# A change to a kernel

A Trainium2 kernel in raw Bass. Each change is traced through the code before it is run; then its result is given, and at the end why.

## The inputs

The reference program's inputs, by name, type and shape:

~~~text
x: float32 [4, 512, 512]
itok_BxS_13_99985: int32 [4, 512]
ctx_2048: float32 [4, 512, 512]
L0_attn_Wq: float32 [512, 512]
L0_attn_Wk: float32 [512, 512]
L0_attn_Wv: float32 [512, 512]
L0_attn_Wo: float32 [512, 512]
L0_ffn_w_gate: float32 [512, 2048]
L0_ffn_w_up: float32 [512, 2048]
L0_ffn_w_down: float32 [2048, 512]
~~~

## The kernel

This version passes the check below. Parts that the changes do not touch are left out, as marked.

~~~python
from contextlib import ExitStack
import concourse.bass as bass
from concourse import mybir
F32 = mybir.dt.float32
F32R = mybir.dt.float32r
BF16 = mybir.dt.bfloat16
F16 = mybir.dt.float16
I32 = mybir.dt.int32
ALU = mybir.AluOpType
ACT = mybir.ActivationFunctionType
AX = mybir.AxisListType
P = 128
HEADS = 16
EPS = 1e-5
NEG = -3.0e38
def wait_apart(eng, passed, waits):
    for sem, value in waits:
        eng.wait_ge(sem, value)
    eng.sem_inc(passed, 1)
def matmul3(pe, out, a, b, steps, first=0, last=None):
    chain = [(k, i, j) for k in range(steps) for i, j in ((0, 0), (0, 1), (1, 0))]
    last = len(chain) if last is None else last
    for n in range(first, last):
# ... lines 24 to 29 stand in the diff
    HD = D // HEADS
    SLOTS = P // HD
    HPT = P // HD
# ... lines 33 to 39 stand in the diff
        def sb(name, shape, dt):
# ... lines 41 to 49 stand in the diff
        v_rest = [sb(f"v_rest{i}", [P, D], F32) for i in range(2)]
        v_tail = sb("v_tail", [P, NB - 1, D], F32)
        probs = [sb(f"probs{i}", [P, T], F32) for i in range(RS_)]
# ... lines 53 to 61 stand in the diff
        rsum = sb("rsum", [P, NB, HEADS], F32)
        c_up = sb("c_up", [P, NB, HEADS], F32)
        n_up = sb("n_up", [P, NB, HEADS], F32)
        den = sb("den", [P, NB, HEADS], F32)
        den2 = sb("den2", [P, NB, HEADS], F32)
        rinv = sb("rinv", [P, NB, HEADS], F32)
        z = [sb(f"z{i}", [P, D], F32) for i in range(2)]
        x1 = [sb(f"x1_{i}", [P, D], F32) for i in range(2)]
        idx = sb("idx", [P, NB], I32)
        s_sc = [sem(f"s_sc{i}") for i in range(2)]
        s_idx = sem("s_idx")
# ... lines 73 to 78 stand in the diff
        s_xh = sem("s_xh")
        s_xl = sem("s_xl")
        s_xres = sem("s_xres")
        s_vp = sem("s_vp")
        s_v0 = sem("s_v0")
        s_vr = sem("s_vr")
        s_v1 = sem("s_v1")
        s_v2 = sem("s_v2")
        s_sf = sem("s_sf")
        s_sfe = sem("s_sfe")
        s_pj = sem("s_pj")
        s_pjh = sem("s_pjh")
        s_pjl = sem("s_pjl")
        s_dw = sem("s_dw")
        s_st = [sem("s_stq"), sem("s_stk")]
        s_S = sem("s_S")
        s_mx = sem("s_mx")
        s_nm = sem("s_nm")
        s_e = sem("s_e")
        s_T = sem("s_T")
        s_hi = sem("s_hi")
        s_lo = sem("s_lo")
# ... lines 101 to 108 stand in the diff
        s_wo = sem("s_wo")
# ... lines 110 to 133 stand in the diff
                    pool.indirect_dma_start(sorted_rows, bass.IndirectOffsetOnAxis(idx[:, r:r + 1], 0),
# ... lines 135 to 173 stand in the diff
                if last == 3 * KT:
                    ins.then_inc(s_pj, 1)
            def scores(b, u):
                m, h, r = units[u]
# ... lines 178 to 202 stand in the diff
                for n, (j, half, part) in enumerate(chain):
# ... lines 204 to 251 stand in the diff
            def split_proj(b, g):
                side = g % 2
                act.wait_ge(s_pj, b * 2 * NM + g + 1)
                act.wait_ge(s_dw, b * 2 * NM * 32 + max(g - 1, 0) * 32)
                act.activation(qk_hl[side][0][:, :], PJ[:, :], ACT.Copy,
                               scale=(scale if side == 0 else 1.0)).then_inc(s_pjh, 1)
            def exps(b, u):
                m, h, r = units[u]
                c = m * HPT + h
# ... lines 261 to 303 stand in the diff
            def split_proj(b, g):
                side = g % 2
                dve.wait_ge(s_pjh, b * 2 * NM + g + 1)
                dve.scalar_tensor_tensor(out=qk_hl[side][1][:, :], in0=PJ[:, :],
                                         scalar=(scale if side == 0 else 1.0),
                                         in1=qk_hl[side][0][:, :].bitcast(F32), op0=ALU.mult,
                                         op1=ALU.subtract).then_inc(s_pjl, 1)
            def maxima(b, u):
# ... lines 312 to 318 stand in the diff
                if r < NB - 1:
                    dve.tensor_scalar(nmax[:, r, c:c + 1], smax[:, r, c:c + 1], 0.0, -1.0, ALU.max,
                                      ALU.mult).then_inc(s_nm, 1)
                else:
                    dve.tensor_scalar(nmax[:, r, c:c + 1], smax[:, r, c:c + 1], -1.0, None,
                                      ALU.mult).then_inc(s_nm, 1)
# ... lines 325 to 407 stand in the diff
        sb = lambda n, shape: ctx.enter_context(nc.sbuf_tensor(f"{name}_{n}", shape, F32))
        self.stats = sb("stats", [P, ring, 6])
        self.mv = sb("mv", [P, ring, 2])
        self.var = sb("var", [P, ring, 1])
        self.r = sb("r", [P, ring, 1])
        self.half = sb("half", [P, 1])
        self.s_half = ctx.enter_context(nc.semaphore(f"{name}_s_half"))
        self.s_passed = [ctx.enter_context(nc.semaphore(f"{name}_s_passed{i}")) for i in range(2)]
        self.s_st = ctx.enter_context(nc.semaphore(f"{name}_s_stats"))
        self.s_mv = ctx.enter_context(nc.semaphore(f"{name}_s_mv"))
        self.s_ve = ctx.enter_context(nc.semaphore(f"{name}_s_ve"))
        self.s_r = ctx.enter_context(nc.semaphore(f"{name}_s_r"))
# ... lines 420 to 429 stand in the diff
    def rstd(self, pool, n, i):
        wait_apart(pool, self.s_passed[1], [(self.s_mv, n + 1)])
        pool.tensor_scalar(self.var[:, i, :], self.mv[:, i, 1:2], EPS, None, ALU.add).then_inc(self.s_ve, 1)
        pool.wait_ge(self.s_ve, n + 1)
        pool.tensor_tensor(self.r[:, i, :], self.var[:, i, :], self.half[:, :], ALU.pow).then_inc(self.s_r, 1)
def setup(nc, w_dram, w_split, ident, D):
    KT = D // P
    wh, wl = w_split
    n_w = len(w_dram)
    with ExitStack() as ctx:
        raw = [ctx.enter_context(nc.sbuf_tensor(f"w_raw{i}", [P, KT, D], F32)) for i in range(n_w)]
        s_w = [ctx.enter_context(nc.semaphore(f"s_w{i}")) for i in range(n_w)]
        s_id = ctx.enter_context(nc.semaphore("s_id"))
        s_wh = ctx.enter_context(nc.semaphore("s_wh"))
# ... lines 444 to 449 left out
        def _(pool):
            pool.memset(ident[:, :], 0.0).then_inc(s_id, 1)
            pool.wait_ge(s_id, 1)
            pool.affine_select(out=ident[:, :], in_=ident[:, :], compare_op=ALU.not_equal, fill=1.0, base=0,
                               pattern=[[-1, P]], channel_multiplier=1).then_inc(s_id, 1)
        @block.scalar
        def _(act):
            for i in range(n_w):
                act.wait_ge(s_w[i], 16)
                act.activation(wh[i][:, :, :], raw[i][:, :, :], ACT.Copy).then_inc(s_wh, 1)
        @block.vector
        def _(dve):
            for i in range(n_w):
                dve.wait_ge(s_wh, i + 1)
                dve.tensor_tensor(wl[i][:, :, :], raw[i][:, :, :], wh[i][:, :, :].bitcast(F32), ALU.subtract)
def route(nc, tok_dram, idx_all, tile_expert, sorted_rows, N, E, VOCAB, D):
# ... lines 466 to 468 left out
    with ExitStack() as ctx:
        def sb(name, shape, dt=F32):
            return ctx.enter_context(nc.sbuf_tensor(name, shape, dt))
# ... lines 472 to 476 left out
        before = sb("before", [P, P], BF16)
# ... lines 478 to 497 left out
        s_c = ctx.enter_context(nc.semaphore("s_rc"))
# ... lines 499 to 504 left out
        def _(sp):
            sp.dma_start(tok[:, :], tok_dram).then_inc(s_tok, 16)
            sp.wait_ge(s_c, 1)
            with sp.Fori(0, NS) as t:
# ... lines 509 to 511 left out
        def _(pool):
            pool.memset(zero[:, :], 0.0).then_inc(s_c, 1)
            pool.memset(ones[:, :], 1.0).then_inc(s_c, 1)
            pool.memset(before[:, :], 1.0).then_inc(s_c, 1)
            pool.iota(tile_i[:, :], [[P, NS]], base=0, channel_multiplier=0).then_inc(s_c, 1)
            pool.wait_ge(s_c, 4)
            pool.affine_select(out=before[:, :], in_=before[:, :], compare_op=ALU.is_gt, fill=0.0, base=0,
                               pattern=[[1, P]], channel_multiplier=-1).then_inc(s_c, 1)
        @block.tensor
        def _(pe):
            pe.wait_ge(s_c, 5)
# ... lines 523 to 528 left out
        def _(dve):
            count = [0]
            def step(ins):
                count[0] += 1
                ins.then_inc(s_v, 1)
                dve.wait_ge(s_v, count[0])
# ... lines 535 to 540 left out
            step(dve.tensor_tensor(onehot[:, :, :], ge[:, 0:E, :], ge[:, 1:E + 1, :], ALU.subtract))
            step(dve.tensor_copy(onehot_bf[:, :, :], onehot[:, :, :]))
            while count[0] < N_ONEHOT:
                step(dve.memset(run[count[0] % 2][:, :, :], 0.0))
# ... lines 545 to 548 left out
            while shift < NT:
                step(dve.tensor_tensor(run[1 - i][:, :, NT:], run[i][:, :, NT:],
                                       run[i][:, :, NT - shift:2 * NT - shift], ALU.add))
                shift, i = 2 * shift, 1 - i
            step(dve.tensor_tensor(rank[:, :, :], run[i][:, :, NT:], total[:, :, :], ALU.subtract))
            step(dve.tensor_tensor(at[:, :, :], inside[:, :, :], rank[:, :, :], ALU.add))
            step(dve.tensor_scalar(n_pad[:, :], run[i][:, :, 2 * NT - 1], float(P - 1), None, ALU.add))
# ... lines 556 to 559 left out
            for e in range(1, E):
                step(dve.tensor_tensor(base[:, e:e + 1], base[:, e - 1:e], rows_f[:, e - 1:e], ALU.add))
            step(dve.tensor_tensor(at2[:, :, :], at[:, :, :], base[:, :].unsqueeze(2).broadcast_to([P, E, NT]),
                                   ALU.add))
            step(dve.tensor_tensor(at[:, :, :], at2[:, :, :], onehot[:, :, :], ALU.mult))
            step(dve.tensor_reduce(pos[:, :], at[:, :, :].rearrange("p e t -> p t e"), AX.X, ALU.add))
# ... lines 566 to 569 left out
            step(dve.tensor_reduce(expert_f[:, :], past[:, :, :].rearrange("p e t -> p t e"), AX.X, ALU.add))
            step(dve.tensor_copy(tile_expert[:, :], expert_f[:, :]))
def experts(nc, big, ident, tile_expert, ctx_t, sorted_rows, out_rows, N, E, D):
    KT = D // P
    NS = N // P + E - 1
    m_hl = [b[:, 0:E * KT * D].rearrange("p (e k n) -> p e k n", e=E, k=KT) for b in big]
    src = sorted_rows.rearrange("(t p) d -> t p d", p=P)
    dst = out_rows.rearrange("(t p) d -> t p d", p=P)
    with ExitStack() as ctx:
        def sb(name, shape, dt=F32):
            return ctx.enter_context(nc.sbuf_tensor(name, shape, dt))
        def sem(name):
            return ctx.enter_context(nc.semaphore(name))
        raw = [sb(f"m_raw{i}", [P, KT, D]) for i in range(2)]
        rows = [sb(f"rows{i}", [P, D]) for i in range(2)]
        xt = [[sb(f"xt_{h}{i}", [P, KT, P], F32R) for i in range(2)] for h in ("hi", "lo")]
        sg = [sb(f"sg{i}", [P, D]) for i in range(2)]
        gu = [sb(f"gu{i}", [P, D]) for i in range(2)]
        gt = [[sb(f"gt_{h}{i}", [P, KT, P], F32R) for i in range(2)] for h in ("hi", "lo")]
        y = [sb(f"y{i}", [P, D]) for i in range(2)]
        bank = [ctx.enter_context(nc.psum_tensor(f"e_bank{i}", [P, 512], F32)) for i in range(8)]
        XB, UB, GB, YB = bank[0:2], bank[2:4], bank[4:6], bank[6:8]
# ... lines 592 to 594 left out
        s_xT, s_xh, s_xl = sem("s_xT"), sem("s_xTh"), sem("s_xTl")
# ... lines 596 to 635 left out
        def _(pe):
            def x_transposes(n, i):
                pe.wait_ge(s_rows[i], (n - i) * 8 + 16)
                pe.wait_ge(s_xl, n - 1 if not isinstance(n, int) or n > 1 else 0)
                for k in range(KT):
                    ins = pe.transpose(XB[i][:, k * P:(k + 1) * P], rows[i][:, k * P:(k + 1) * P], ident[:, :])
                ins.then_inc(s_xT, 1)
            def gu_transposes(n, i):
# ... lines 644 to 646 left out
                for k in range(KT):
                    ins = pe.transpose(GB[i][:, k * P:(k + 1) * P], gu[i][:, k * P:(k + 1) * P], ident[:, :])
                ins.then_inc(s_gT, 1)
# ... lines 650 to 653 left out
            def step(n, i, where):
                pe.wait_ge(s_ml, E)
                pe.wait_ge(s_xl, n + 1)
# ... lines 657 to 674 left out
        def _(act):
            for e in range(E):
                act.wait_ge(s_raw[e % 2], 16 * (e // 2 + 1))
                act.activation(m_hl[0][:, e, :, :], raw[e % 2][:, :, :], ACT.Copy).then_inc(s_mh, 1)
            def x_hi(n, i):
# ... lines 680 to 682 left out
                act.activation(xt[0][i][:, :, :].rearrange("p k t -> p (k t)"), XB[i][:, :],
                               ACT.Copy).then_inc(s_xh, 1)
            def step(n, i, where):
# ... lines 686 to 696 left out
                act.activation(gt[0][i][:, :, :].rearrange("p k t -> p (k t)"), GB[i][:, :],
                               ACT.Copy).then_inc(s_gh, 1)
# ... lines 699 to 707 left out
        def _(dve):
# ... lines 709 to 712 left out
            def lo(dst_hl, banks, i, s_in, s_out, n):
                dve.wait_ge(s_in, n + 1)
                dve.tensor_tensor(dst_hl[1][i][:, :, :].rearrange("p k t -> p (k t)"), banks[i][:, :],
                                  dst_hl[0][i][:, :, :].rearrange("p k t -> p (k t)").bitcast(F32),
                                  ALU.subtract).then_inc(s_out, 1)
# ... lines 718 to 727 left out
def norm_and_turn(nc, big, x2, ident, idx_all, x1_rows, expert_rows, N, D):
    KT = D // P
    NT = N // P
    G = 4
    xt = [b[:, 0:KT * N].rearrange("p (k n) -> p k n", k=KT) for b in big]
    with ExitStack() as ctx:
        def sb(name, shape, dt=F32):
            return ctx.enter_context(nc.sbuf_tensor(name, shape, dt))
        def sem(name):
            return ctx.enter_context(nc.semaphore(name))
        x1 = [sb(f"x1r{i}", [P, D]) for i in range(G)]
# ... lines 739 to 742 left out
        ln = LayerNorm(nc, ctx, "ln2", D)
        bank = [ctx.enter_context(nc.psum_tensor(f"n_bank{i}", [P, 512], F32)) for i in range(4)]
        s_x1 = [sem(f"s_x1r{i}") for i in range(G)]
        s_yg = [sem(f"s_yg{i}") for i in range(G)]
        s_idx, s_x2 = sem("s_idx2"), sem("s_x2")
        s_z = [sem(f"s_z2_{i}") for i in range(G)]
# ... lines 749 to 773 left out
        def _(dve):
            def lo(c, r):
                dve.wait_ge(s_th, c * G + r + 1)
                t = xt[1][:, :, bass.ds((c * G + r) * P, P)]
                h = xt[0][:, :, bass.ds((c * G + r) * P, P)].bitcast(F32)
                dve.tensor_tensor(t, bank[r][:, :].rearrange("p (k t) -> p k t", k=KT), h,
                                  ALU.subtract).then_inc(s_tl[r], 1)
# ... lines 781 to 792 left out
        def _(pe):
            with pe.Fori(0, NT // G) as c:
                for r in range(G):
                    pe.wait_ge(s_x2, c * G + r + 1)
                    pe.wait_ge(s_tl[r], c)
                    for k in range(KT):
                        ins = pe.transpose(bank[r][:, k * P:(k + 1) * P],
# ... lines 800 to 810 left out
def ffn(nc, big, x2, gate, up, down, out_rows, N, D, I):
    KT = D // P
    J = 4
    TW = 512
    RW = TW // P
    CH = J * P
# ... lines 817 to 822 left out
    with ExitStack() as ctx:
        def sb(name, shape, dt=F32):
            return ctx.enter_context(nc.sbuf_tensor(name, shape, dt))
        def sem(name):
            return ctx.enter_context(nc.semaphore(name))
        w_raw = [sb(f"fw_raw{i}", [P, D]) for i in range(RING)]
        wg = [sb(f"wg_{h}", [P, J, KT, P], F32R) for h in ("hi", "lo")]
        wu = [sb(f"wu_{h}", [P, J, KT, P], F32R) for h in ("hi", "lo")]
        wd = [sb(f"wd_{h}", [P, J, D], F32R) for h in ("hi", "lo")]
# ... lines 832 to 836 left out
        hs = [sb(f"hs_{x}", [P, J, TW], F32R) for x in ("hi", "lo")]
        ln = LayerNorm(nc, ctx, "ln3", D)
        bank = [ctx.enter_context(nc.psum_tensor(f"f_bank{i}", [P, 512], F32)) for i in range(8)]
        GB, UB, YB = bank[0:2], bank[2:4], bank[4:8]
# ... lines 841 to 845 left out
        s_x3, s_out = sem("s_x3"), sem("s_fout")
# ... lines 847 to 965 left out
        def _(dve):
# ... lines 967 to 993 left out
            def choose(c, r):
# ... lines 995 to 1007 left out
                for j, (op, least) in enumerate(((ALU.is_ge, 1.5), (ALU.is_ge, 0.5), (ALU.is_le, 0.5),
                                                 (ALU.is_le, 1.5))):
                    ins = dve.scalar_tensor_tensor(out=hr[:, j, :], in0=wins[:, j, :], scalar=least,
# ... lines 1011 to 1057 left out
def build(nc, x, x_t, tok, ctx_t, wq, wk, wv, wo, gate, up, down, out):
    B, T, D = x.shape
    N = B * T
    E = ctx_t.shape[0]
    I = down.shape[0]
    VOCAB = 25000
    KT = D // P
# ... lines 1065 to 1071 left out
    with ExitStack() as ctx:
        def sb(name, shape, dt):
            return ctx.enter_context(nc.sbuf_tensor(name, shape, dt))
        ident = sb("ident", [P, P], F32)
# ... lines 1076 to 1078 left out
        with ExitStack() as wctx:
            w_split = [[wctx.enter_context(nc.sbuf_tensor(f"w{n}_{h}", [P, KT, D], F32R)) for n in "qkvo"]
# ... lines 1081 to 1085 left out
        big = [sb(f"big_{h}", [P, max(E * KT * D, KT * N)], F32R) for h in ("hi", "lo")]
# ... lines 1087 to 1122 left out
~~~

## The check

Each version is built for the chip and then run in the instruction-level simulator with its race detector on. The run must end, and the outputs must be finite and agree with the reference within bounds. A version can fail by a data race, a semaphore race, a deadlock, NaN or inf, wrong values, a read of memory that it has not written, or a refusal by the build. The simulator fills memory that was never written with NaN and refuses most reads of bytes that still belong to an earlier tile.

## Change 1, to the kernel above

~~~diff
--- before.py
+++ after.py
@@ -24,6 +24,7 @@
         k, i, j = chain[n]
         ins = pe.matmul(out, a(k, i), b(k, j), start=(n == 0), stop=(n == len(chain) - 1))
     return ins
+CFG = dict(ahead=(2, 1, -1, -1, -2), rings=(3, 3), t3=False, order=(3, 2, 1, 0))
 def attention(nc, w_split, ident, idx_all, x_t, x_rows, x1_rows, sorted_rows, scratch, B, T, D):
     KT = D // P
     NB = T // P
@@ -33,7 +34,8 @@
     NM = D // P
     UPM = HPT * NB
     UPB = NM * UPM
-    RS_, PR = 3, 3
+    AHEAD_S, AHEAD_MAX, AHEAD_HI, AHEAD_LO, AHEAD_V = CFG["ahead"]
+    RS_, PR = CFG["rings"]
     scale = 1.0 / float(T) ** 0.5
     wh, wl = w_split
     with ExitStack() as ctx:
@@ -41,9 +43,10 @@
             return ctx.enter_context(nc.sbuf_tensor(name, shape, dt))
         def sem(name):
             return ctx.enter_context(nc.semaphore(name))
-        x_raw = sb("x_raw", [P, KT, T], F32)
+        x_raw = sb("x_raw", [P, KT * T], F32)
+        x_turned = x_raw[:, :].rearrange("p (k t) -> p k t", k=KT)
+        x_res = x_raw[:, :].rearrange("p (r d) -> p r d", r=NB)
         x_hl = [sb("x_hi", [P, KT, T], F32R), sb("x_lo", [P, KT, T], F32R)]
-        x_res = sb("x_res", [P, NB, D], F32)
         qk_hl = [[sb(f"{n}_{h}", [P, T], F32R) for h in ("hi", "lo")] for n in "qk"]
         stack = [[sb(f"{n}_stack{i}", [P, HPT, T], F32R) for i in range(2)] for n in "qk"]
         v3 = sb("v3", [P, NB, 3, D], BF16)
@@ -53,9 +56,10 @@
         pt_hi = [sb(f"pt_hi{i}", [P, T], F16) for i in range(PR)]
         pt_lo = [sb(f"pt_lo{i}", [P, T], F16) for i in range(PR)]
         o_raw = sb("o_raw", [P, NB, HEADS, HD], F32)
-        o_tmp = sb("o_tmp", [P, NB - 1, HEADS, HD], F32)
+        o_tmp = [sb(f"o_tmp{i}", [P, NB - 1, HPT, HD], F32) for i in range(2)]
         ot_hl = [[sb(f"ot_{h}{i}", [P, KT, P], F32R) for i in range(2)] for h in ("hi", "lo")]
         mask = sb("mask", [P, T], F32)
+        minus_one = sb("minus_one", [P, 1], F32)
         ones_bf = sb("ones_bf", [P, P], BF16)
         smax = sb("smax", [P, NB, HEADS], F32)
         nmax = sb("nmax", [P, NB, HEADS], F32)
@@ -73,6 +77,8 @@
         ln = LayerNorm(nc, ctx, "ln1", D)
         bank = [ctx.enter_context(nc.psum_tensor(f"bank{i}", [P, 512], F32)) for i in range(8)]
         S, TP, OB, PJ = bank[0:3], bank[3:5], bank[5:7], bank[7]
+        VB, SF, OT, WB = bank[0:4], bank[0:3], bank[5:7], (bank[4], bank[7])
+        SR, TR, OR = len(S), len(TP), len(OB)
         s_const = sem("s_const")
         s_passed, s_passed_sp = sem("s_passed"), sem("s_passed_sp")
         s_xraw = sem("s_xraw")
@@ -101,8 +107,8 @@
         s_pv = sem("s_pv")
         s_oe = sem("s_oe")
         s_c = sem("s_c")
-        s_t = sem("s_t")
-        s_on = sem("s_on")
+        s_t = [sem("s_t_pool"), sem("s_t_dve")]
+        s_on = [sem("s_on_pool"), sem("s_on_dve")]
         s_ot = sem("s_ot")
         s_oth = sem("s_oth")
         s_otl = sem("s_otl")
@@ -110,24 +116,61 @@
         s_z = sem("s_z")
         s_x1 = sem("s_x1")
         s_x1d = [sem(f"s_x1d{i}") for i in range(2)]
-        units = [(u // UPM, (u // NB) % HPT, NB - 1 - u % NB) for u in range(UPB)]
+        units = [(u // UPM, (u // NB) % HPT, CFG['order'][u % NB]) for u in range(UPB)]
+        starts = {2: (0, 3), 3: (5, 3), 4: (10, 2), 5: (17, 2), 6: (25, 2), 7: (32, 2), 8: (47, 2), 9: (54, 2)}
+        pieces = {}
+        for g, (first, n) in starts.items():
+            for i in range(0, 3 * KT, n):
+                pieces[first + i // n] = (g, i, i + n)
+        split_at = {first + 3 * KT // n: g for g, (first, n) in starts.items()}
+        x_split_at = {39 + 2 * k: k for k in range(KT)}
         def cols(r):
             return (r + 1) * P
+        def norm_heads(eng, side, b, m):
+            per_batch = (NM - 1, 1)[side]
+            n = (b * per_batch + (m if side == 0 else 0)) * 5
+            hs = slice(m * HPT, (m + 1) * HPT)
+            count = [0]
+            def link(ins):
+                count[0] += 1
+                ins.then_inc(s_t[side], 1)
+                eng.wait_ge(s_t[side], n + count[0])
+            eng.wait_ge(s_e, b * UPB + (m + 1) * UPM)
+            eng.wait_ge(s_c, b * NM + m + 1)
+            eng.wait_ge(s_oe, b * NM + m + 1)
+            link(eng.tensor_tensor(den[:, :, hs], c_up[:, :, hs], n_up[:, :, hs], ALU.mult))
+            link(eng.tensor_tensor(den2[:, :, hs], den[:, :, hs], rsum[:, :, hs], ALU.add))
+            if side == 0:
+                link(eng.tensor_tensor(rinv[:, :, hs], den2[:, :, hs],
+                                       minus_one[:, :].unsqueeze(2).broadcast_to([P, NB, HPT]), ALU.pow))
+            else:
+                link(eng.reciprocal(rinv[:, :, hs], den2[:, :, hs]))
+            link(eng.tensor_tensor(o_tmp[side][:, :, :, :],
+                                   v_tail[:, :, m * P:(m + 1) * P].rearrange("p r (h d) -> p r h d", h=HPT),
+                                   c_up[:, 0:NB - 1, hs].unsqueeze(3).broadcast_to([P, NB - 1, HPT, HD]), ALU.mult))
+            link(eng.tensor_tensor(o_raw[:, 0:NB - 1, hs, :], o_raw[:, 0:NB - 1, hs, :], o_tmp[side][:, :, :, :],
+                                   ALU.add))
+            ins = eng.tensor_tensor(o_raw[:, :, hs, :], o_raw[:, :, hs, :],
+                                    rinv[:, :, hs].unsqueeze(3).broadcast_to([P, NB, HPT, HD]), ALU.mult)
+            ins.then_inc(s_on[side], 1)
         block = ctx.enter_context(nc.Block())
         @block.gpsimd
         def _(pool):
             pool.memset(mask[:, :], 1.0).then_inc(s_const, 1)
             ln.start(pool)
             pool.memset(ones_bf[:, :], 1.0).then_inc(s_const, 1)
+            pool.memset(minus_one[:, :], -1.0).then_inc(s_const, 1)
             for r in range(NB):
                 pool.memset(n_up[:, r, :], float((NB - 1 - r) * P)).then_inc(s_const, 1)
-            pool.wait_ge(s_const, 2 + NB)
+            pool.wait_ge(s_const, 3 + NB)
             pool.affine_select(out=mask[:, T - P:T], in_=mask[:, T - P:T], compare_op=ALU.is_ge, fill=0.0,
                                base=0, pattern=[[-1, P]], channel_multiplier=1).then_inc(s_const, 1)
             with pool.Fori(0, B) as b:
                 for i in range(2):
                     pool.wait_ge(s_sc[i], b * (NB // 2) * 16)
                 pool.tensor_copy(idx[:, :], idx_all[:, bass.ds(b * NB, NB)]).then_inc(s_idx, 1)
+                for m in range(NM - 1):
+                    norm_heads(pool, 0, b, m)
                 for r in range(NB):
                     ln.rstd(pool, b * NB + r, r)
                     wait_apart(pool, ln.s_passed[1], [(s_x1, b * NB + r + 1)] + [(s_idx, b + 1)] * (r == 0))
@@ -135,39 +178,54 @@
                                             x1[r % 2][:, :], None).then_inc(s_sc[r % 2], 16)
             for i in range(2):
                 pool.wait_ge(s_sc[i], B * (NB // 2) * 16)
-        NCONST = 3 + NB
+        NCONST = 4 + NB
         @block.sync
         def _(sp):
-            with sp.Fori(0, B) as b:
-                sp.wait_ge(s_xl, b * KT)
-                sp.dma_start(x_raw[:, :, :], x_t[b]).then_inc(s_xraw, 16)
-                for g in range(2 * NM):
-                    m, side = g // 2, g % 2
-                    hd = scratch[side]
-                    sp.wait_ge(s_pjh, b * 2 * NM + g + 1)
-                    sp.dma_start(hd[0], qk_hl[side][0][:, :].bitcast(F32)).then_inc(s_dw, 16)
-                    sp.wait_ge(s_pjl, b * 2 * NM + g + 1)
-                    sp.dma_start(hd[1], qk_hl[side][1][:, :].bitcast(F32)).then_inc(s_dw, 16)
-                    wait_apart(sp, s_passed_sp, [(s_dw, (b * 2 * NM + g + 1) * 32)])
-                    sp.wait_ge(s_S, b * UPB + max(m - 1, 0) * UPM)
-                    order = (0, 1, 0, 1) if side == 0 else (0, 0, 1, 1)
-                    for slot, half in enumerate(order):
-                        sp.dma_start(stack[side][m % 2][slot * HD:(slot + 1) * HD, :, :].bitcast(F32),
-                                     hd[half].rearrange("(h r) t -> r h t", r=HD)).then_inc(s_st[side], 16)
-                    if g == 1:
-                        sp.wait_ge(s_z, b * NB)
-                        sp.dma_start(x_res[:, :, :], x_rows[b]).then_inc(s_xres, 16)
+            def stack_up(b, g):
+                m, side = g // 2, g % 2
+                hd = scratch[side]
+                sp.wait_ge(s_pjh, b * 2 * NM + g + 1)
+                sp.dma_start(hd[0], qk_hl[side][0][:, :].bitcast(F32)).then_inc(s_dw, 16)
+                sp.wait_ge(s_pjl, b * 2 * NM + g + 1)
+                sp.dma_start(hd[1], qk_hl[side][1][:, :].bitcast(F32)).then_inc(s_dw, 16)
+                wait_apart(sp, s_passed_sp, [(s_dw, (b * 2 * NM + g + 1) * 32)])
+                sp.wait_ge(s_S, b * UPB + max(m - 1, 0) * UPM)
+                order = (0, 1, 0, 1) if side == 0 else (0, 0, 1, 1)
+                for slot, half in enumerate(order):
+                    sp.dma_start(stack[side][m % 2][slot * HD:(slot + 1) * HD, :, :].bitcast(F32),
+                                 hd[half].rearrange("(h r) t -> r h t", r=HD)).then_inc(s_st[side], 16)
+            def batch(b, more):
+                if more:
+                    sp.wait_ge(s_xl, (b + 1) * KT)
+                    sp.wait_ge(s_z, b * NB)
+                    sp.dma_start(x_turned, x_t[b + 1]).then_inc(s_xraw, 16)
+                for g in range(2, 2 * NM):
+                    stack_up(b, g)
+                sp.wait_ge(s_xl, (b + 1 + more) * KT)
+                if not more:
+                    sp.wait_ge(s_z, b * NB)
+                sp.dma_start(x_res, x_rows[b]).then_inc(s_xres, 16)
+                if more:
+                    stack_up(b, 2 * NM)
+                    stack_up(b, 2 * NM + 1)
                 for r in range(NB):
                     sp.wait_ge(s_x1, b * NB + r + 1)
                     sp.dma_start(x1_rows[b][:, r, :], x1[r % 2][:, :]).then_inc(s_x1d[r % 2], 16)
+            sp.dma_start(x_turned, x_t[0]).then_inc(s_xraw, 16)
+            stack_up(0, 0)
+            stack_up(0, 1)
+            with sp.Fori(0, B - 1) as b:
+                batch(b, True)
+            batch(B - 1, False)
             for i in range(2):
                 sp.wait_ge(s_x1d[i], B * NB // 2 * 16)
         @block.tensor
         def _(pe):
             pe.wait_ge(s_const, NCONST)
             def project(b, g, first, last):
-                m, side = g // 2, g % 2
+                m, side = g // 2 % NM, g % 2
                 if first == 0:
+                    pe.wait_ge(s_xl, (b + 1 + g // (2 * NM)) * KT)
                     pe.wait_ge(s_pjl, b * 2 * NM + g)
                 ins = matmul3(pe, PJ[:, :], lambda k, i: (wh, wl)[i][side][:, k, m * P:(m + 1) * P],
                               lambda k, j: x_hl[j][:, k, :], KT, first, last)
@@ -178,25 +236,25 @@
                 if u % UPM == 0:
                     for side in range(2):
                         pe.wait_ge(s_st[side], (b * NM + m + 1) * 16 * SLOTS)
-                if u >= 3:
-                    pe.wait_ge(s_e, b * UPB + u - 2)
-                pe.matmul(S[u % 3][:, 0:cols(r)], stack[0][m % 2][:, h, r * P:(r + 1) * P],
+                if u >= SR:
+                    pe.wait_ge(s_e, b * UPB + u - SR + 1)
+                pe.matmul(S[u % SR][:, 0:cols(r)], stack[0][m % 2][:, h, r * P:(r + 1) * P],
                           stack[1][m % 2][:, h, 0:cols(r)], start=True, stop=True).then_inc(s_S, 1)
             def transposes(b, u):
                 _, _, r = units[u]
                 pe.wait_ge(s_e, b * UPB + u + 1)
-                if u >= 2:
-                    pe.wait_ge(s_lo, b * UPB + u - 1)
+                if u >= TR:
+                    pe.wait_ge(s_lo, b * UPB + u - TR + 1)
                 for j in range(r + 1):
-                    ins = pe.transpose(TP[u % 2][:, j * P:(j + 1) * P], probs[u % RS_][:, j * P:(j + 1) * P],
+                    ins = pe.transpose(TP[u % TR][:, j * P:(j + 1) * P], probs[u % RS_][:, j * P:(j + 1) * P],
                                        ident[:, :])
                 ins.then_inc(s_T, 1)
             def values(b, u):
                 m, h, r = units[u]
-                if u % UPM == 0 and m >= 2:
-                    pe.wait_ge(s_oe, b * NM + m - 1)
+                if u % UPM == 0 and m >= OR:
+                    pe.wait_ge(s_oe, b * NM + m - OR + 1)
                 pe.wait_ge(s_lo, b * UPB + u + 1)
-                out = OB[m % 2][:, (h * NB + r) * HD:(h * NB + r + 1) * HD]
+                out = OB[m % OR][:, (h * NB + r) * HD:(h * NB + r + 1) * HD]
                 c = (m * HPT + h) * HD
                 chain = [(j, half, part) for j in range(r + 1)
                          for half, part in ((0, 0), (0, 1), (0, 2), (1, 0), (1, 1))]
@@ -204,48 +262,65 @@
                     p = (pt_hi, pt_lo)[half][u % PR][:, j * P:(j + 1) * P]
                     ins = pe.matmul(out, p, v3[:, j, part, c:c + HD], start=(n == 0), stop=(n == len(chain) - 1))
                 ins.then_inc(s_pv, 1)
-            with pe.Fori(0, B) as b:
-                pe.wait_ge(s_xl, (b + 1) * KT)
-                for j in range(NB):
-                    matmul3(pe, bank[j][:, :], lambda k, i: x_hl[i][:, k, j * P:(j + 1) * P],
-                            lambda k, i: (wh, wl)[i][2][:, k, :], KT).then_inc(s_vp, 1)
-                project(b, 0, 0, 3 * KT)
+            def v_product(j):
+                matmul3(pe, VB[j][:, :], lambda k, i: x_hl[i][:, k, j * P:(j + 1) * P],
+                        lambda k, i: (wh, wl)[i][2][:, k, :], KT).then_inc(s_vp, 1)
+            def v_sums(b):
+                pe.wait_ge(s_v2, (b + 1) * NB)
                 for n in range(NB - 1):
-                    j = NB - 1 - n
-                    if n == 0:
-                        pe.wait_ge(s_z, b * NB)
-                        pe.wait_ge(s_v2, (b + 1) * NB)
                     for part in range(3):
-                        ins = pe.matmul(bank[4 + n][:, :], ones_bf[:, :], v3[:, j, part, :],
+                        ins = pe.matmul(SF[n][:, :], ones_bf[:, :], v3[:, NB - 1 - n, part, :],
                                         start=(part == 0), stop=(part == 2))
                     ins.then_inc(s_sf, 1)
-                project(b, 1, 0, 3 * KT)
+            def turn_heads(b, r):
+                if r == 0:
+                    pe.wait_ge(s_on[0], (b + 1) * (NM - 1))
+                    pe.wait_ge(s_on[1], b + 1)
+                if r >= 2:
+                    pe.wait_ge(s_otl, b * NB + r - 1)
+                for k in range(KT):
+                    ins = pe.transpose(OT[r % 2][:, k * P:(k + 1) * P],
+                                       o_raw[:, r, k * HPT:(k + 1) * HPT, :].rearrange("p h d -> p (h d)"),
+                                       ident[:, :])
+                ins.then_inc(s_ot, 1)
+            def out_product(b, r):
+                pe.wait_ge(s_otl, b * NB + r + 1)
+                if r >= 2:
+                    pe.wait_ge(s_z, b * NB + r - 1)
+                matmul3(pe, WB[r % 2][:, :], lambda k, i: ot_hl[i][r % 2][:, k, :],
+                        lambda k, i: (wh, wl)[i][3][:, k, :], KT).then_inc(s_wo, 1)
+            def batch(b, more):
                 pe.wait_ge(s_sfe, (b + 1) * (NB - 1))
-                for u in range(-2, UPB + 2):
-                    if u + 2 < UPB:
-                        scores(b, u + 2)
+                for u in range(-AHEAD_S, UPB - AHEAD_V):
+                    if u + AHEAD_S < UPB:
+                        scores(b, u + AHEAD_S)
+                    if u == 0:
+                        pe.wait_ge(s_z, b * NB)
                     if 0 <= u < UPB:
                         transposes(b, u)
-                    if u >= 2:
-                        values(b, u - 2)
-                    if u >= 0 and u // UPM + 1 < NM:
-                        s, m = u % UPM, u // UPM + 1
-                        if s < 4:
-                            project(b, 2 * m, 3 * s, 3 * s + 3)
-                        elif 5 <= s < 9:
-                            project(b, 2 * m + 1, 3 * s - 15, 3 * s - 12)
-                for r in range(NB + 1):
-                    if r < NB:
-                        pe.wait_ge(s_on, b * NB + r + 1)
-                        for k in range(KT):
-                            ins = pe.transpose(bank[r][:, k * P:(k + 1) * P],
-                                               o_raw[:, r, k * HPT:(k + 1) * HPT, :].rearrange("p h d -> p (h d)"),
-                                               ident[:, :])
-                        ins.then_inc(s_ot, 1)
-                    if r >= 1:
-                        pe.wait_ge(s_otl, b * NB + r)
-                        matmul3(pe, bank[3 + r][:, :], lambda k, i: ot_hl[i][(r - 1) % 2][:, k, :],
-                                lambda k, i: (wh, wl)[i][3][:, k, :], KT).then_inc(s_wo, 1)
+                    if u in pieces and (more or pieces[u][0] < 2 * NM):
+                        project(b, *pieces[u])
+                    if u + AHEAD_V >= 0:
+                        values(b, u + AHEAD_V)
+                if more:
+                    for j in range(NB):
+                        v_product(j)
+                turn_heads(b, 0)
+                turn_heads(b, 1)
+                if more:
+                    v_sums(b + 1)
+                for r in range(NB):
+                    out_product(b, r)
+                    if r + 2 < NB:
+                        turn_heads(b, r + 2)
+            project(0, 0, 0, 3 * KT)
+            project(0, 1, 0, 3 * KT)
+            for j in range(NB):
+                v_product(j)
+            v_sums(0)
+            with pe.Fori(0, B - 1) as b:
+                batch(b, True)
+            batch(B - 1, False)
         @block.scalar
         def _(act):
             act.wait_ge(s_const, NCONST)
@@ -261,43 +336,60 @@
                 act.wait_ge(s_nm, b * UPB + u + 1)
                 if u >= RS_:
                     act.wait_ge(s_T, b * UPB + u - RS_ + 1)
-                act.activation(probs[u % RS_][:, 0:cols(r)], S[u % 3][:, 0:cols(r)], ACT.Exp,
+                act.activation(probs[u % RS_][:, 0:cols(r)], S[u % SR][:, 0:cols(r)], ACT.Exp,
                                bias=nmax[:, r, c:c + 1], accum_out=rsum[:, r, c:c + 1]).then_inc(s_e, 1)
             def hi(b, u):
                 _, _, r = units[u]
                 act.wait_ge(s_T, b * UPB + u + 1)
                 if u >= PR:
                     act.wait_ge(s_pv, b * UPB + u - PR + 1)
-                act.activation(pt_hi[u % PR][:, 0:cols(r)], TP[u % 2][:, 0:cols(r)], ACT.Copy).then_inc(s_hi, 1)
-            with act.Fori(0, B) as b:
+                act.activation(pt_hi[u % PR][:, 0:cols(r)], TP[u % TR][:, 0:cols(r)], ACT.Copy).then_inc(s_hi, 1)
+            def x_split(b, k):
                 act.wait_ge(s_xraw, (b + 1) * 16)
-                for k in range(KT):
-                    act.activation(x_hl[0][:, k, :], x_raw[:, k, :], ACT.Copy).then_inc(s_xh, 1)
-                for j in range(NB):
-                    act.wait_ge(s_vp, b * NB + j + 1)
-                    act.activation(v3[:, j, 0, :], bank[j][:, :], ACT.Copy).then_inc(s_v0, 1)
-                    act.wait_ge(s_vr, b * NB + j + 1)
-                    act.activation(v3[:, j, 1, :], v_rest[j % 2][:, :], ACT.Copy).then_inc(s_v1, 1)
-                split_proj(b, 0)
-                split_proj(b, 1)
-                for u in range(UPB + 1):
+                act.activation(x_hl[0][:, k, :], x_turned[:, k, :], ACT.Copy).then_inc(s_xh, 1)
+            def v_split(b, j):
+                act.wait_ge(s_vp, b * NB + j + 1)
+                act.activation(v3[:, j, 0, :], VB[j][:, :], ACT.Copy).then_inc(s_v0, 1)
+                act.wait_ge(s_vr, b * NB + j + 1)
+                act.activation(v3[:, j, 1, :], v_rest[j % 2][:, :], ACT.Copy).then_inc(s_v1, 1)
+            def above(b, m):
+                act.wait_ge(s_nm, b * UPB + (m + 1) * UPM)
+                act.activation(c_up[:, :, m * HPT:(m + 1) * HPT], nmax[:, :, m * HPT:(m + 1) * HPT],
+                               ACT.Exp).then_inc(s_c, 1)
+            def batch(b, more):
+                for u in range(UPB - AHEAD_HI):
                     if u < UPB:
                         exps(b, u)
-                    if u >= 1:
-                        hi(b, u - 1)
-                    if u // UPM + 1 < NM:
-                        if u % UPM == 4:
-                            split_proj(b, 2 * (u // UPM + 1))
-                        elif u % UPM == 9:
-                            split_proj(b, 2 * (u // UPM + 1) + 1)
-                act.wait_ge(s_nm, (b + 1) * UPB)
-                act.activation(c_up[:, :, :], nmax[:, :, :], ACT.Exp).then_inc(s_c, 1)
+                    if u + AHEAD_HI >= 0:
+                        hi(b, u + AHEAD_HI)
+                    if u in split_at and (more or split_at[u] < 2 * NM):
+                        split_proj(b, split_at[u])
+                    if more and u in x_split_at:
+                        if x_split_at[u] == 0:
+                            act.wait_ge(s_pj, (b + 1) * 2 * NM)
+                        x_split(b + 1, x_split_at[u])
+                    if u % UPM == 1 and UPM < u < UPB:
+                        above(b, u // UPM - 1)
+                above(b, NM - 1)
+                if more:
+                    act.wait_ge(s_pv, (b + 1) * UPB)
+                    for j in range(NB):
+                        v_split(b + 1, j)
                 for r in range(NB):
                     act.wait_ge(s_ot, b * NB + r + 1)
                     if r >= 2:
                         act.wait_ge(s_wo, b * NB + r - 1)
-                    act.activation(ot_hl[0][r % 2][:, :, :].rearrange("p k t -> p (k t)"), bank[r][:, :],
+                    act.activation(ot_hl[0][r % 2][:, :, :].rearrange("p k t -> p (k t)"), OT[r % 2][:, :],
                                    ACT.Copy).then_inc(s_oth, 1)
+            for k in range(KT):
+                x_split(0, k)
+            split_proj(0, 0)
+            split_proj(0, 1)
+            for j in range(NB):
+                v_split(0, j)
+            with act.Fori(0, B - 1) as b:
+                batch(b, True)
+            batch(B - 1, False)
         @block.vector
         def _(dve):
             dve.wait_ge(s_const, NCONST)
@@ -312,7 +404,7 @@
                 m, h, r = units[u]
                 c = m * HPT + h
                 wait_apart(dve, s_passed, [(s_S, b * UPB + u + 1)])
-                dve.tensor_tensor_reduce(out=S[u % 3][:, 0:cols(r)], in0=S[u % 3][:, 0:cols(r)],
+                dve.tensor_tensor_reduce(out=S[u % SR][:, 0:cols(r)], in0=S[u % SR][:, 0:cols(r)],
                                          in1=mask[:, T - cols(r):T], scale=1.0, scalar=NEG, op0=ALU.mult,
                                          op1=ALU.max, accum_out=smax[:, r, c:c + 1]).then_inc(s_mx, 1)
                 dve.wait_ge(s_mx, b * UPB + u + 1)
@@ -325,83 +417,87 @@
             def lo(b, u):
                 _, _, r = units[u]
                 dve.wait_ge(s_hi, b * UPB + u + 1)
-                dve.tensor_tensor(pt_lo[u % PR][:, 0:cols(r)], TP[u % 2][:, 0:cols(r)],
+                dve.tensor_tensor(pt_lo[u % PR][:, 0:cols(r)], TP[u % TR][:, 0:cols(r)],
                                   pt_hi[u % PR][:, 0:cols(r)], ALU.subtract).then_inc(s_lo, 1)
             def copy_out(b, m):
                 dve.wait_ge(s_pv, b * UPB + (m + 1) * UPM)
                 dve.tensor_copy(o_raw[:, :, m * HPT:(m + 1) * HPT, :].rearrange("p r h d -> p h r d"),
-                                OB[m % 2][:, :].rearrange("p (h r d) -> p h r d", h=HPT, r=NB)).then_inc(s_oe, 1)
-            def link(ins, b, n):
-                ins.then_inc(s_t, 1)
-                dve.wait_ge(s_t, b * CH + n)
-            CH = 5
-            with dve.Fori(0, B) as b:
-                for k in range(KT):
-                    dve.wait_ge(s_xh, b * KT + k + 1)
-                    dve.tensor_tensor(x_hl[1][:, k, :], x_raw[:, k, :], x_hl[0][:, k, :].bitcast(F32),
-                                      ALU.subtract).then_inc(s_xl, 1)
-                for j in range(NB):
-                    dve.wait_ge(s_v0, b * NB + j + 1)
-                    dve.tensor_tensor(v_rest[j % 2][:, :], bank[j][:, :], v3[:, j, 0, :],
-                                      ALU.subtract).then_inc(s_vr, 1)
-                    dve.wait_ge(s_v1, b * NB + j + 1)
-                    dve.tensor_tensor(v3[:, j, 2, :], v_rest[j % 2][:, :], v3[:, j, 1, :],
-                                      ALU.subtract).then_inc(s_v2, 1)
-                split_proj(b, 0)
+                                OB[m % OR][:, :].rearrange("p (h r d) -> p h r d", h=HPT, r=NB)).then_inc(s_oe, 1)
+            def x_split(b, k):
+                dve.wait_ge(s_xh, b * KT + k + 1)
+                dve.tensor_tensor(x_hl[1][:, k, :], x_turned[:, k, :], x_hl[0][:, k, :].bitcast(F32),
+                                  ALU.subtract).then_inc(s_xl, 1)
+            def v_split(b, j):
+                dve.wait_ge(s_v0, b * NB + j + 1)
+                dve.tensor_tensor(v_rest[j % 2][:, :], VB[j][:, :], v3[:, j, 0, :], ALU.subtract).then_inc(s_vr, 1)
+                dve.wait_ge(s_v1, b * NB + j + 1)
+                dve.tensor_tensor(v3[:, j, 2, :], v_rest[j % 2][:, :], v3[:, j, 1, :],
+                                  ALU.subtract).then_inc(s_v2, 1)
+            def v_above(b):
                 for n in range(NB - 1):
                     r = NB - 2 - n
                     dve.wait_ge(s_sf, b * (NB - 1) + n + 1)
                     if n == 0:
-                        dve.tensor_copy(v_tail[:, r, :], bank[4 + n][:, :]).then_inc(s_sfe, 1)
+                        dve.tensor_copy(v_tail[:, r, :], SF[n][:, :]).then_inc(s_sfe, 1)
                     else:
                         dve.wait_ge(s_sfe, b * (NB - 1) + n)
-                        dve.tensor_tensor(v_tail[:, r, :], bank[4 + n][:, :], v_tail[:, r + 1, :],
+                        dve.tensor_tensor(v_tail[:, r, :], SF[n][:, :], v_tail[:, r + 1, :],
                                           ALU.add).then_inc(s_sfe, 1)
-                split_proj(b, 1)
-                for u in range(-1, UPB + 1):
-                    if u + 1 < UPB:
-                        maxima(b, u + 1)
-                    if u >= 1:
-                        lo(b, u - 1)
-                    if u >= 0 and u // UPM + 1 < NM:
-                        if u % UPM == 4:
-                            split_proj(b, 2 * (u // UPM + 1))
-                        elif u % UPM == 9:
-                            split_proj(b, 2 * (u // UPM + 1) + 1)
-                    if u % UPM == 5 and u >= UPM:
+            def turned_lo(b, r):
+                dve.wait_ge(s_oth, b * NB + r + 1)
+                if r >= 2:
+                    dve.wait_ge(s_wo, b * NB + r - 1)
+                dve.tensor_tensor(ot_hl[1][r % 2][:, :, :].rearrange("p k t -> p (k t)"), OT[r % 2][:, :],
+                                  ot_hl[0][r % 2][:, :, :].rearrange("p k t -> p (k t)").bitcast(F32),
+                                  ALU.subtract).then_inc(s_otl, 1)
+            def add_x(b, r):
+                dve.wait_ge(s_wo, b * NB + r + 1)
+                dve.wait_ge(s_xres, (b + 1) * 16)
+                dve.wait_ge(s_x1, b * NB + max(r - 1, 0))
+                dve.tensor_tensor(z[r % 2][:, :], WB[r % 2][:, :], x_res[:, r, :], ALU.add).then_inc(s_z, 1)
+                ln.statistics(dve, z[r % 2], s_z, b * NB + r + 1, b * NB + r, r)
+            def norm_rows(b, r):
+                dve.wait_ge(s_x1d[r % 2], (b * (NB // 2) + r // 2) * 16)
+                dve.wait_ge(s_sc[r % 2], (b * (NB // 2) + r // 2) * 16)
+                ln.scale(dve, z[r % 2], x1[r % 2], b * NB + r, r, s_x1)
+            def batch(b, more):
+                for u in range(-AHEAD_MAX, UPB - AHEAD_LO):
+                    if u + AHEAD_MAX < UPB:
+                        maxima(b, u + AHEAD_MAX)
+                    if u + AHEAD_LO >= 0:
+                        lo(b, u + AHEAD_LO)
+                    if u in split_at and (more or split_at[u] < 2 * NM):
+                        split_proj(b, split_at[u])
+                    if more and u in x_split_at:
+                        x_split(b + 1, x_split_at[u])
+                    if u % UPM == 1 - AHEAD_V and UPM <= u < UPB:
                         copy_out(b, u // UPM - 1)
-                dve.wait_ge(s_c, b + 1)
-                dve.wait_ge(s_e, (b + 1) * UPB)
-                link(dve.tensor_tensor(den[:, :, :], c_up[:, :, :], n_up[:, :, :], ALU.mult), b, 1)
-                link(dve.tensor_tensor(den2[:, :, :], den[:, :, :], rsum[:, :, :], ALU.add), b, 2)
-                link(dve.reciprocal(rinv[:, :, :], den2[:, :, :]), b, 3)
-                up = c_up[:, 0:NB - 1, :].unsqueeze(3).broadcast_to([P, NB - 1, HEADS, HD])
-                link(dve.tensor_tensor(o_tmp[:, :, :, :], v_tail[:, :, :].rearrange("p r (h d) -> p r h d", h=HEADS),
-                                       up, ALU.mult), b, 4)
                 copy_out(b, NM - 1)
-                dve.wait_ge(s_oe, (b + 1) * NM)
-                link(dve.tensor_tensor(o_raw[:, 0:NB - 1, :, :], o_raw[:, 0:NB - 1, :, :], o_tmp[:, :, :, :],
-                                       ALU.add), b, 5)
+                norm_heads(dve, 1, b, NM - 1)
+                if more:
+                    for j in range(NB):
+                        v_split(b + 1, j)
+                turned_lo(b, 0)
+                turned_lo(b, 1)
+                if more:
+                    v_above(b + 1)
                 for r in range(NB):
-                    dve.tensor_tensor(o_raw[:, r, :, :], o_raw[:, r, :, :],
-                                      rinv[:, r, :].unsqueeze(2).broadcast_to([P, HEADS, HD]), ALU.mult).then_inc(s_on, 1)
-                for r in range(NB + 1):
-                    if r < NB:
-                        dve.wait_ge(s_oth, b * NB + r + 1)
-                        if r >= 2:
-                            dve.wait_ge(s_wo, b * NB + r - 1)
-                        dve.tensor_tensor(ot_hl[1][r % 2][:, :, :].rearrange("p k t -> p (k t)"), bank[r][:, :],
-                                          ot_hl[0][r % 2][:, :, :].rearrange("p k t -> p (k t)").bitcast(F32),
-                                          ALU.subtract).then_inc(s_otl, 1)
+                    add_x(b, r)
+                    if r + 2 < NB:
+                        turned_lo(b, r + 2)
                     if r >= 1:
-                        q = r - 1
-                        dve.wait_ge(s_wo, b * NB + q + 1)
-                        dve.wait_ge(s_xres, (b + 1) * 16)
-                        dve.wait_ge(s_x1d[q % 2], (b * (NB // 2) + q // 2) * 16)
-                        dve.wait_ge(s_sc[q % 2], (b * (NB // 2) + q // 2) * 16)
-                        dve.tensor_tensor(z[q % 2][:, :], bank[4 + q][:, :], x_res[:, q, :],
-                                          ALU.add).then_inc(s_z, 1)
-                        ln.norm(dve, z[q % 2], x1[q % 2], s_z, b * NB + q + 1, b * NB + q, q, s_x1)
+                        norm_rows(b, r - 1)
+                norm_rows(b, NB - 1)
+            for k in range(KT):
+                x_split(0, k)
+            split_proj(0, 0)
+            split_proj(0, 1)
+            for j in range(NB):
+                v_split(0, j)
+            v_above(0)
+            with dve.Fori(0, B - 1) as b:
+                batch(b, True)
+            batch(B - 1, False)
 class LayerNorm:
     def __init__(self, nc, ctx, name, D, ring=4):
         self.D = D
@@ -420,10 +516,14 @@
     def start(self, pool):
         pool.memset(self.half[:, :], -0.5).then_inc(self.s_half, 1)
     def norm(self, dve, z, out, s_z, z_count, n, i, s_out):
+        self.statistics(dve, z, s_z, z_count, n, i)
+        self.scale(dve, z, out, n, i, s_out)
+    def statistics(self, dve, z, s_z, z_count, n, i):
         dve.wait_ge(s_z, z_count)
         dve.bn_stats(self.stats[:, i, :], z[:, :]).then_inc(self.s_st, 1)
         wait_apart(dve, self.s_passed[0], [(self.s_st, n + 1)])
         dve.bn_aggr(self.mv[:, i, :], self.stats[:, i, :]).then_inc(self.s_mv, 1)
+    def scale(self, dve, z, out, n, i, s_out):
         dve.wait_ge(self.s_r, n + 1)
         dve.tensor_scalar(out[:, :], z[:, :], self.mv[:, i, 0:1], self.r[:, i, :], ALU.subtract,
                           ALU.mult).then_inc(s_out, 1)
~~~

### Trace

**1. Hunks in order.**
- `CFG` is added. `AHEAD_*` = 2, 1, -1, -1, -2, and the rings stay 3, 3.
- `x_raw` becomes flat; `x_turned` and `x_res` are two views of it.
- `o_tmp` becomes two tiles. `minus_one` is new.
- Bank aliases: VB 0-3, SF 0-2, OT 5-6, WB (4, 7), beside S 0-2, TP 3-4, OB 5-6, PJ 7.
- `s_t` and `s_on` become pairs. `pieces`, `split_at`, `x_split_at` and `norm_heads` are new.
- Pool: one more memset, and `norm_heads` for m=0..2.
- Sync: `stack_up`, and a batch that prefetches x of batch b+1.
- PE, ScalarE and VectorE: prologue, `Fori(0, B-1)`, last batch; projections g=8, 9 belong to the next batch.
- `LayerNorm.norm` is split into `statistics` and `scale`.

**2. Sizes.** D=T=512 fits the bank shapes, so KT=NB=NM=HPT=SLOTS=4, HD=32, UPM=16, UPB=64. The views need KT\*T = NB\*D = 2048, which agrees. `x_res` (8 KiB) disappears and `o_tmp` goes from 6144 to 3072 bytes, so space shrinks. The constants are mask, ones, minus_one, four `n_up` and the select: 8 = `NCONST = 4 + NB`. The inner wait of 7 covers the seven memsets. `order` (3,2,1,0) equals the old `NB - 1 - u % NB`.

**3. Schedule by hand.** The pieces are g2 at u 0-3, g3 5-8, g4 10-15, g5 17-22, g6 25-30, g7 32-37, g8 47-52, g9 54-59. Splits come at 4, 9, 16, 23, 31, 38, 53, 60. Every last piece ends at 12 = `3 * KT`, so `s_pj` fires once per g. No piece collides with another.

**4. Does x_raw lose data between its two uses?** Sync in batch b waits `s_xl >= (b+1)*4` and `s_z >= b*4`, then loads x of b+1. The first covers both readers of the old x (ScalarE through `s_xh`, then VectorE), the second the old residual. The residual load waits `s_xl >= (b+2)*4`, after all four new splits. Those run at u=39, 41, 43, 45 and `s_xraw` wants (b+2)\*16, matching the prologue load plus b+1 loads. The last batch waits `s_xl` B\*4 and `s_z` (B-1)\*4. Both uses are fenced.

**5. x_hl overwritten while PE reads it?** ScalarE waits `s_pj >= (b+1)*8` before k=0. That is g7's last matmul, at PE u=37. V products of batch b came earlier on PE, and the Trainium skill's TensorE page says matmuls complete in program order. VectorE writes the low part after `s_xh`. Project g8 waits `s_xl >= (b+2)*4`, so it and the later V products see the full new tile.

**6. Scratch DRAM and stacks.** `stack_up` for g+2 rewrites `scratch[side]` with no wait on g's stack loads. Does anything order that? For g4, `s_pj` 5 comes from the piece at PE u=15; `scores(16)` at PE u=14 waited `s_st` for m=1. For g6, the last piece is at u=30, after `scores(32)` in the same iteration, which waited m=2. For g8 the pieces follow `scores(48)` at u=46. Next-batch g2 follows `scores(b+1,0)`. This also keeps the two generations of `s_st` increments apart. Stack reuse: g8 has m=4 and waits `s_S >= 64b+48`, just the last reader m=2 of stack 0. Next-batch g2 waits `64(b+1)`, the end of m=3.

**7. qk_hl reuse.** ScalarE waits `s_dw >= (8b+g-1)*32`, groups 0..g-2. For next-batch g2 this is 8b+9 groups, including g8's stores. Sync starts each group only after the previous count was full, so no partial increments can fill in.

**8. PJ, bank 7, against WB[1].** The g9 readers (u=60) precede `turned_lo(b,1)` on VectorE's FIFO; `out_product(b,1)` waits `s_otl >= 4b+2`. In the other direction, the next `project` at u=0 follows `wait_ge(s_z, b*NB)`. The same wait protects TP[1]=bank 4=WB[0], first rewritten at u=1.

**9. Does v_product, which has no wait, hit live banks?** Banks 0-2: `transposes(63)` waited `s_e` 64. Bank 3: `values(63)` waited `s_lo` 64, so hi and lo of 62 are past. SF over VB: `v_sums(b+1)` waits `s_v2 >= (b+2)*4`. Scores over SF: batch start waits `s_sfe`. v3: ScalarE waits `s_pv >= (b+1)*64` before `v_split`. That wait also protects `pt_hi` of the next u<3.

**10. OB and OT share banks 5-6.** `turn_heads(b,0)` waits `s_on[0] >= 3(b+1)` and `s_on[1] >= b+1`; the latter follows copy_out of m=3, itself after m=2's. Turn r=2 waits `s_otl` 4b+1, so both readers of OT[0] are finished. Next-batch `values(0)` comes after the `s_z` wait.

**11. norm_heads.** Are the counts right? Five links per call: pool n=(3b+m)\*5, vector n=5b. `above` runs at u=17, 33, 49 and after the loop, giving `s_c` 4 per batch. copy_out runs at u=19, 35, 51 and at the end; at u=19 `s_pv` 16 comes from PE u=17, while VectorE has already needed `scores(20)` from PE u=18, so no cycle. Pool touches SBUF only, and its `pow` on `tensor_tensor` is the form `rstd` uses. Every partition stays on its own core. The slices of `den`, `rinv` and `o_raw` are disjoint by head.

**12. v_tail under pool's read?** `v_above(b+1)` follows `turned_lo(b,0)` on VectorE, which waits `s_oth`, from `s_ot`, from `s_on[0]` full. Pool has finished. The same chain covers `c_up`, `rsum`, `nmax` and `o_raw` at the next batch. Pool's first read of `v_tail` is behind `s_oe`, issued after `v_above` and after PE's `s_sfe` wait.

**13. Tail.** VectorE: add0, turned2, add1, turned3, norm0, add2, norm1, add3, norm2, norm3. add2 wants `s_x1` 4b+1, from norm0; add3 wants 4b+2. `out_product(2)` wants `s_z` 4b+1, from add0. Act and VectorE for r=2 want `s_wo` 4b+1, from `out_product(0)`. Pool's `rstd(1)` follows its `s_x1` 4b+1 wait; norm0 comes before norm1, so it proceeds. `mv` is a ring of four and `scale` waits `s_r`.

**14. Cycles across engines.** PE u=47 needs VectorE u=45, which needs scores(46) from PE u=44. PE u=54 needs VectorE u=53, which needs scores(54) from PE u=52. PE turns r=0 and 1 before `v_sums`, so VectorE's `turned_lo` before `v_above` is fed. Sync finishes g8 and g9 before waiting `s_x1`. Nothing closes a loop.

**15. Weighing.** The riskiest new access is the scratch rewrite for g6, held by `scores(32)` preceding the last piece at u=30; `pe.wait_ge(s_st[side], ...)` closes it. The x_raw overlay is next, closed by `sp.wait_ge(s_xl, (b + 1 + more) * KT)`. No fault appeared; what remains is a missed transitive order or a builder rule. The forecast is a pass.

Verdict before the run: it passes the check (chance of passing: 83 in 100).

### Result

The version passed the check.

## Why change 1 passed

A near version failed with a data race:

~~~text
RaceCondition: Single-core race (core 0)
WRITE(z0) without proper synchronization with prior op READ(z0) which is DVE instruction #359, but this WRITE is only synchronized with DVE instructions through #356.
Prior Instruction I-5842 : DVE TensorScalarPtr wait:S[ln1_s_r]>=R[DVE_tmp_5787] out=[dt.float32@x1_0_set:[[512, 128], [1, 512]]] in=[dt.float32@z0_set:[[512, 128], [1, 512]], dt.float32@ln1_mv_set:[[8, 128], [1, 1]], dt.float32@ln1_r_set:[[4, 128], [1, 1]]] op0=AluOpType.subtract reverse0=False op1=AluOpType.mult reverse1=False apply_transpose=False is_tensor_scalar_addr=False is_scalar_tensor_tensor=False is_tensor_tensor_scan=False negate_second_output=False  update:S[s_x1]++1
[cut]
~~~

From that version to this one:

~~~diff
--- before.py
+++ after.py
@@ -454,4 +454,5 @@
                 dve.wait_ge(s_wo, b * NB + r + 1)
                 dve.wait_ge(s_xres, (b + 1) * 16)
+                dve.wait_ge(s_x1, b * NB + max(r - 1, 0))
                 dve.tensor_tensor(z[r % 2][:, :], WB[r % 2][:, :], x_res[:, r, :], ALU.add).then_inc(s_z, 1)
                 ln.statistics(dve, z[r % 2], s_z, b * NB + r + 1, b * NB + r, r)
~~~

The easiest place to break was the two-tile `z` ring. `add_x(b, r)` writes `z[r % 2]`, which `norm_rows(b, r - 2)` reads in `ln.scale`. VectorE's tail runs add0, turned2, add1, turned3, norm0, add2. In the passing kernel, `dve.wait_ge(s_x1d[q % 2], ...)` stood before the add into `z`. For q = 2 it asked for (2b+1)\*16, the store of row 0, which sync issues only after `s_x1`. The change moves that wait into `norm_rows`, after the add. `dve.wait_ge(s_x1, b * NB + max(r - 1, 0))` replaces it: 4b+1 for r = 2 (norm0), 4b+2 for r = 3 (norm1), and 4b for r = 0 and 1 (the whole previous batch).

The near version lacks exactly this line. Its message gives the rule: between two VectorE compute instructions, a write needs synchronization with an earlier read. The read is the `TensorScalarPtr` of `z0` into `x1_0` that updates `s_x1`, #359; the write is covered only through #356. The pair is likely norm0 and add2. Counting compute instructions back from #359 gives turned3, row 1's `bn_aggr`, then its `bn_stats` at #356, which is the last one awaited, through `s_st`.

The trace in hindsight. The forecast was right, but no step tested the line that the near version lacked. Step 13 comes closest: "add2 wants `s_x1` 4b+1, from norm0". The number is right, yet it serves only to show that no cycle forms; the reuse of `z[r % 2]` and the move of the `s_x1d` wait behind the add are never asked about. Step 15 ranks the scratch rewrite and the `x_raw` overlay as riskiest and leaves `z` out. The result settles, for the checker, the doubt in step 15 about "a missed transitive order or a builder rule". What the unprotected overwrite would do on a chip is not run.

To carry over. When a fused add-and-normalize step is split and interleaved across rows, list for each ring tile the last reader and the wait before its next writer. A wait that moves with the second half may have guarded the first half's write, and this checker wants that order even between two VectorE instructions.
